# A change to a kernel

A Trainium2 kernel in raw Bass. Each change is traced through the code before it is run; then its result is given, and at the end why.

## The inputs

From the reference program:

~~~python
kernel_name = 'mk_seq_postln_d1_jaxref_r4_b4b142'
~~~

The reference program's inputs, by name, type and shape:

~~~text
L0_attn_x: float32 [1, 4096, 256]
L0_attn_norm_w: float32 [2, 256]
L0_attn_in_proj_w: float32 [2, 1024, 256]
L0_attn_conv_w: float32 [2, 512, 4]
L0_attn_conv_b: float32 [2, 512]
L0_attn_x_proj_w: float32 [2, 48, 512]
L0_attn_dt_w: float32 [2, 512, 16]
L0_attn_dt_b: float32 [2, 512]
L0_attn_A_log: float32 [2, 512, 16]
L0_attn_Dp: float32 [2, 512]
L0_attn_out_w: float32 [2, 256, 512]
L0_ffn_choice_w: float32 [8, 256]
L0_ffn_w1: float32 [8, 256, 512]
L0_ffn_w2: float32 [8, 512, 256]
~~~

## The kernel

This version passes the check below. Parts that the changes do not touch are left out, as marked.

~~~python
from contextlib import ExitStack
import concourse.bass as bass
from concourse import mybir
F32 = mybir.dt.float32
BF16 = mybir.dt.bfloat16
U32 = mybir.dt.uint32
ALU = mybir.AluOpType
ACT = mybir.ActivationFunctionType
AXX = mybir.AxisListType.X
P = 128
T = 4096
D = 256
DK = D // P
E = 512
ET = E // P
N = 16
R = 16
TAPS = 4
BETA = 0.6
EPS = 1e-5
NL = 2
TC = 256
NC = T // TC
GC = NL * NC
# ... lines 25 to 35 stand in the diff
P_NORM = 0
P_CW = P_NORM + DK
# ... lines 38 to 41 left out
NX = 8
CAP = T * 2 // NX
F = 512
FK = F // P
TT = T // P
CG = CAP // P
GRP = 4
NG = TT // GRP
# ... lines 50 to 54 left out
def take_waits(eng, waited):
    eng.sem_inc(waited, 1)
# ... lines 57 to 67 left out
def job_xp(g):
    return JOBS * g + 5
def job_dt(g, i):
    return JOBS * g + 6 + i
def job_u(g, k, b):
    return JOBS * g + (8 + b if k in (0, GC - 1) else (10, 11, 13, 14)[b])
def job_z(g, c, i):
    return JOBS * g + i + (12 if c == GC - 1 else 17)
def build_mamba(nc, ins, seq):
    with ExitStack() as ctx:
        def sb(name, shape, dt=F32):
            return ctx.enter_context(nc.sbuf_tensor(name, shape, dt))
        def ps(name, shape, dt=F32):
            return ctx.enter_context(nc.psum_tensor(name, shape, dt))
        def sem(name):
            return ctx.enter_context(nc.semaphore(name))
        c_dram = nc.dram_tensor("c_rows", [2, NB, N, BT], F32, kind="Internal").ap()
        w_in = sb("w_in", [P, DK, 2 * E])
        w_out = sb("w_out", [P, ET, D])
        w_xp = sb("w_xp", [P, ET, DBC])
        w_dt = sb("w_dt", [DBC, E])
# ... lines 89 to 95 stand in the diff
        ln_ssq = sb("ln_ssq", [P, TJ])
# ... lines 97 to 104 stand in the diff
        eps_col = sb("eps_col", [P, 1])
        one_col = sb("one_col", [P, 1])
        halo = sb("halo", [P, ET, TAPS - 1])
# ... lines 108 to 116 stand in the diff
        wdiag = sb("wdiag", [P, ET, TAPS, P])
        first = sb("first", [P, ET, N])
        hlast = sb("hlast", [P, ET, N])
        y = [sb(f"y{q}", [P, ET, TC]) for q in range(2)]
        xo = sb("xo", [P, TJ, D])
        pv = [ps(f"pv{s}", [P, N, BT]) for s in range(2)]
        pp = [ps(f"pp{s}", [P, 2, TC]) for s in range(2)]
        flat = [t[:].rearrange("p e t -> p (e t)") for t in pp]
# ... lines 125 to 138 stand in the diff
        def chunks(prologue, front, main, post):
            def steady(eng, start):
                with eng.Fori(0, (NC - 4) // 2) as i:
# ... lines 142 to 159 left out
        def starts_layer(c):
            return c % NC == 0
# ... lines 162 to 169 left out
        def _(sp):
# ... lines 171 to 182 left out
            def load_x(g, c):
                if c:
                    sp.wait_ge(s["proj_done"], job_xt(g - 1, c - 1) + 1)
                    take_waits(sp, s["waited_sp"])
                if c <= NC:
                    sp.wait_ge(s["x_copied"], 16)
                if c >= NC:
                    sp.wait_ge(s["xo_stored"], 16 * (g - (NC - 1)))
                    take_waits(sp, s["waited_sp"])
                sp.dma_start(x_in[:], seq[bass.ds(g * TC, TC), :].rearrange(
                    "(j p) d -> p j d", p=P)).then_inc(s["x_loaded"], 16)
            def store_c(g, c):
                q = c % 2
# ... lines 196 to 202 stand in the diff
                sp.wait_ge(s["c_stored"], 16 * g + 16)
                take_waits(sp, s["waited_sp"])
                for b in range(NB):
                    if c:
                        sp.wait_ge(s["p_done"], NU * (g - 1) + (ET - 1) * NB + b + 1)
                        take_waits(sp, s["waited_sp"])
# ... lines 209 to 265 left out
            sp.wait_ge(s["xo_stored"], 16 * GC)
        @block.scalar
        def _(act):
            def prologue():
                act.dma_start(ident[:], ins["ident"]).then_inc(s["ident_loaded"], 16)
                for l in range(NL):
# ... lines 272 to 277 stand in the diff
                        act.activation(wdiag[:, e, k, :], ident[:], ACT.Copy,
                                       scale=prm[l][:, P_CW + e * TAPS + k:P_CW + e * TAPS + k + 1]
                                       ).then_inc(s["diag_set"], 1)
            def set_rates(g, c):
                act.wait_ge(s["rate_loaded"], 16 * NL)
                for l in range(NL):
                    act.activation(rate[l][:], rate[l][:], ACT.Exp).then_inc(s["rate"], 1)
                act.wait_ge(s["rate"], NL)
            def set_next_diag(g, c):
                if c == NC - 2:
                    act.wait_ge(s["proj_done"], job_conv(NC - 1, NC - 1, 1) + 1)
# ... lines 289 to 340 left out
            def z_silu(i):
                def f(g, c):
                    q, slot = c % 2, job_z(0, c, i) % 2
# ... lines 344 to 353 left out
            def conv_out(i):
                def f(g, c):
                    slot = job_conv(0, c, i) % 2
# ... lines 357 to 363 left out
            def xc_silu(g, c):
# ... lines 365 to 369 left out
                act.activation(xc[q][:], t1, ACT.Silu).then_inc(s["xc_done"], 1)
            def keep_xc(g, c):
                if c:
                    act.wait_ge(s["seeded"], ET * g)
                act.activation(xk[:], xc[c % 2][:, ET - 1, :], ACT.Copy).then_inc(s["xk_done"], 1)
            def exp_ln(g, c):
                load_exp_ln(nc, act)
            def dbc_copy(g, c):
# ... lines 378 to 384 stand in the diff
                    act.wait_ge(s["exp_done"], ET * (g - 1))
                act.wait_ge(s["xc_done"], g + 1)
                for i in range(2):
                    j = job_dt(0, i)
                    act.wait_ge(s["proj_done"], job_dt(g, i) + 1)
# ... lines 390 to 394 left out
                    last.then_inc(s["proj_read"], 1)
                act.wait_ge(s["proj_read"], job_dt(g, 1) + 1)
                act.activation(t1, t1, ACT.Exp, scale=-1.0).then_inc(s["exp_neg_done"], 1)
                act.wait_ge(s["exp_neg_done"], g + 1)
                act.activation(t3, t1, ACT.Identity, bias=one_col[:, 0:1]).then_inc(s["one_plus_done"], 1)
            def softplus_ln(g, c):
                act.wait_ge(s["sum_done"], g + 1)
                act.wait_ge(s["one_plus_done"], g + 1)
                act.activation(t1, t3, ACT.Ln).then_inc(s["ln_done"], 1)
            def ut_copy(b):
                def f(g, c):
                    q, j = c % 2, job_u(0, c, b)
# ... lines 407 to 416 stand in the diff
                    if n0 == 0:
                        act.wait_ge(s["dl_done"], g + 1)
                        if c:
                            act.wait_ge(s["nsum_done"], ET * (g - 1) + et + 1)
                    for n in range(n0, n1):
                        ins_ = act.activation(da[et][:, :, n, :], dl[q][:, et, :].rearrange(
                            "p (b t) -> p b t", b=NB), ACT.Exp, scale=rate[c // NC][:, et, n:n + 1])
                    if n1 == N:
                        ins_.then_inc(s["exp_done"], 1)
                        act.wait_ge(s["exp_done"], ET * g + et + 1)
                        act.activation(a0[et][:], da[et][:, :, :, 0], ACT.Copy).then_inc(s["a0_copied"], 1)
                        act.wait_ge(s["a0_copied"], ET * g + et + 1)
                        act.activation(da[et][:, :, :, 0], zcol[:].rearrange("p (b n) -> p b n", b=1).broadcast_to([P, NB, N]),
                                       ACT.Copy).then_inc(s["a_done"], 1)
                return f
            def front(g, c):
# ... lines 433 to 444 left out
                    f(0, 0)
# ... lines 446 to 451 stand in the diff
                     ("own", exps(1, 0, N)),
                     ("own", z_silu(0)),
                     ("own", z_silu(1)),
# ... lines 455 to 461 left out
                     ("own", exps(2, 0, 8)),
                     ("front", softplus_in),
                     ("back", seed(3)),
                     ("own", exps(2, 8, 12)),
                     ("front", softplus_ln),
                     ("own", exps(2, 12, N)),
                     ("pre", xnT_scale),
                     ("own", exps(3, 0, 8)),
# ... lines 470 to 473 left out
                     ("own", exps(3, 8, N)),
                     ("front", ut_copy(0)),
                     ("front", ut_copy(1)),
                     ("front", exps(0, 0, 4)),
                     ("pre", xb_copy(1)),
                     ("pre", halo_keep),
                     ("front", ut_copy(2)),
# ... lines 481 to 487 stand in the diff
                    if there(kind, c):
# ... lines 489 to 496 left out
        def _(pe):
# ... lines 498 to 501 left out
            def ring(job, first):
                if first > 1:
                    pe.wait_ge(s["proj_read"], job - 1)
                return first % 2
            def x_transpose(g, c):
                slot = ring(job_xt(g, c), job_xt(0, c) if c == 0 else 2 + job_xt(0, c) % 2)
# ... lines 508 to 512 left out
                i.then_inc(s["proj_done"], 1)
            def project(slot, q, m0):
                for e in range(2):
                    m = m0 + e * P
                    for k in range(DK):
                        mm = pe.matmul(pp[slot][:, e, :], w_in[:, k, m:m + P], xnT[q][:, k, :],
                                       start=(k == 0), stop=(k == DK - 1))
                mm.then_inc(s["proj_done"], 1)
            def x_part(i):
                def f(g, c):
# ... lines 523 to 528 stand in the diff
                    project(slot, c % 2, 2 * i * P)
                return f
            def conv(et):
                def f(g, c):
                    i, e = divmod(et, 2)
                    slot = job_conv(0, c, i) % 2
                    if starts_layer(c):
# ... lines 536 to 541 stand in the diff
                        mm = pe.matmul(pp[slot][:, e, :], wdiag[:, et, k, :], xb[:, et, k:k + TC],
                                       start=(k == 0), stop=(k == TAPS - 1))
                    if e == 1:
                        mm.then_inc(s["proj_done"], 1)
                return f
            def z_part(i):
                def f(g, c):
# ... lines 549 to 554 stand in the diff
                q, slot = c % 2, ring(job_xp(g), job_xp(0))
                pe.wait_ge(s["xc_done"], g + 1)
                if starts_layer(c):
                    pe.wait_ge(s["w_xp_loaded"], 32 * (c // NC + 1))
                for e in range(ET):
                    mm = pe.matmul(flat[slot][0:DBC, 0:TC], w_xp[:, e, :], xc[q][:, e, :],
                                   start=(e == 0), stop=(e == ET - 1))
# ... lines 562 to 582 stand in the diff
                    q, slot = c % 2, ring(job_u(g, c, b), job_u(0, c, b))
                    if b == 0:
                        pe.wait_ge(s["u_done"], g + 1)
                    else:
# ... lines 587 to 618 stand in the diff
                    pe.wait_ge(s["eighths_added"], 16 * (ET * g + et + 1))
                    for n in range(LEFT):
                        mm = pe.matmul(pY[:, 0:TC], ident[:], da[et][:, :, n, :], start=False,
                                       stop=(n == LEFT - 1), skip_group_check=True)
                    mm.then_inc(s["nsum_done"], 1)
                return f
            def out_proj(j):
                def f(g, c):
                    q = c % 2
                    if j == 0:
# ... lines 629 to 631 left out
                        else:
                            pe.wait_ge(s["moving_done"], NB * (g + (2 if c == GC - 2 else 3)))
                        if c == 0:
                            pe.wait_ge(s["w_out_loaded"], 16)
                    for e in range(ET):
                        mm = pe.matmul(pD[:, j * D:(j + 1) * D], y[q][:, e, j * P:(j + 1) * P],
                                       w_out[:, e, :], start=(e == 0), stop=(e == ET - 1))
                    if j == TJ - 1:
                        mm.then_inc(s["out_done"], 1)
                return f
            def front(g, c):
# ... lines 643 to 652 stand in the diff
                     (0, "back", n_sum(1)),
                     (2, "own", z_part(0)),
                     (3, "own", z_part(1)),
# ... lines 656 to 666 left out
                     (12, "own", n_sum(0)),
                     (13, "pre", x_part(1)),
# ... lines 669 to 674 stand in the diff
                table = slots(items, g, c)
                for u in range(NU):
# ... lines 677 to 679 left out
                if c == NC + 1:
# ... lines 681 to 691 left out
        def _(dve):
# ... lines 693 to 709 left out
            def step_input(g, c):
# ... lines 711 to 713 left out
                if c:
                    dve.wait_ge(s["proj_done"], job_u(g - 1, c - 1, NB - 1) + 1)
                dve.scalar_tensor_tensor(t1, dl[q][:], -U_FLOOR, xc[q][:], ALU.min, ALU.mult
                                         ).then_inc(s["u_done"], 1)
            def moving(b):
                def f(g, c):
                    q = c % 2
                    if b == 0:
# ... lines 722 to 731 stand in the diff
                dve.wait_ge(s["a_done"], ET * g + et + 1)
                if c:
                    dve.wait_ge(s["h_done"], NU * (g - 1) + NB * (et + 1))
# ... lines 735 to 739 left out
            def scan_unit(g, c, u):
# ... lines 741 to 752 left out
                for h in range(N // HN):
                    to = slice(h * half, (h + 1) * half)
# ... lines 755 to 769 left out
            def gate(et):
                def f(g, c):
                    q = c % 2
                    dve.wait_ge(s["nsum_done"], ET * g + et + 1)
                    dve.wait_ge(s["proj_read"], job_z(g, c, 1) + 1)
                    if et == 0 and c >= 2:
                        dve.wait_ge(s["out_done"], g - 1)
                    dve.tensor_tensor(y[q][:, et, :], pY[:, 0:TC], sz[q][:, et, :], ALU.mult
                                      ).then_inc(s["gate_done"], 1)
                return f
            def residual(g, c):
                dve.wait_ge(s["out_done"], g + 1)
                dve.wait_ge(s["xo_loaded"], 16 * (g + 1))
                dve.tensor_tensor(xo[:], pD[:].rearrange("p (j d) -> p j d", j=TJ), xo[:], ALU.add
                                  ).then_inc(s["xo_done"], 1)
# ... lines 785 to 791 stand in the diff
                correction(g, c)
                step_size(g, c)
                step_input(g, c)
                for b in range(NB):
                    moving(b)(g, c)
                first_boundary(g, c, 0)
            items = [(1, "back", gate(1)),
                     (3, "own", zero_carry),
                     (5, "back", gate(2)),
# ... lines 801 to 803 left out
                     (9, "front", step_size),
# ... lines 805 to 814 stand in the diff
                    for f in table.get(u, []):
                        f()
                    scan_unit(g, c, u)
            def post(g, c):
                gate(1)(g, c)
                gate(2)(g, c)
                residual(g - 1, c - 1)
                gate(3)(g, c)
                residual(g, c)
# ... lines 824 to 836 stand in the diff
                et, b = unit(u)
                h = da[et][:, b, :, :].rearrange("p n t -> p (n t)")
                pool.wait_ge(s["h_done"], NU * g + u + 1)
# ... lines 840 to 844 left out
                pool.wait_ge(s["p_done"], NU * g + u + 1)
# ... lines 846 to 848 left out
                to = da[et]
# ... lines 850 to 888 left out
def build_experts(nc, ins, x0, x2, out):
    with ExitStack() as ctx:
        def sb(name, shape, dt=F32):
            return ctx.enter_context(nc.sbuf_tensor(name, shape, dt))
        def ps(name, shape, dt=F32):
            return ctx.enter_context(nc.psum_tensor(name, shape, dt))
        def sem(name):
            return ctx.enter_context(nc.semaphore("m_" + name))
# ... lines 897 to 899 left out
        ident = sb("ident2", [P, P])
# ... lines 901 to 928 left out
        same = sb("same", [P, NX, TT])
        rank = sb("rank", [P, NX, TT])
        again = sb("again", [P, NX, TT])
        slot = sb("slot", [P, NX, TT], U32)
# ... lines 933 to 940 left out
        token = sb("token", [P, NX, CG], U32)
        gate = sb("gate", [P, NX, CG])
# ... lines 943 to 955 left out
        names = (
# ... lines 957 to 960 left out
            "out", "eps", "total_set", "waited_sp", "waited_pool")
# ... lines 962 to 967 stand in the diff
        def group(k):
            return slice(k * GRP, (k + 1) * GRP)
        @block.sync
        def _(sp):
            for k in range(NG):
                sp.dma_start(xs[:, group(k), :], rows(x0, k)).then_inc(x_in[k], 16)
                sp.dma_start(x2s[:, group(k), :], rows(x2, k)).then_inc(x_in[k], 16)
            for k in range(NG):
                sp.wait_ge(s["x1"], k + 1)
                sp.dma_start(rows(table, k), xs[:, group(k), :]).then_inc(s["x1_kept"], 16)
# ... lines 978 to 1051 left out
        def _(pe):
# ... lines 1053 to 1061 left out
            for n in range(TT // 2):
# ... lines 1063 to 1066 left out
                for a in range(2):
                    for c in range(DK):
                        mm = pe.transpose(pX[n % 2][:, a, c, :], xs[:, 2 * n + a, c * P:(c + 1) * P], ident[:])
# ... lines 1070 to 1079 left out
            for n in range(2):
                src = (same, gt)[n]
                pe.wait_ge(s["eq"], n + 1)
                flat = src[:].rearrange("p e t -> p (e t)")
                pe.matmul(pR[:, 0, :], upper[:], flat, start=True, stop=True)
                pe.matmul(pR[:, 1, :], ones[:], flat, start=True, stop=True).then_inc(s["ranked"], 1)
            def make_list(e):
                pe.wait_ge(s["grouped"], e + 1)
                pe.wait_ge(s["hot"], e + 1)
                if e >= 2:
                    pe.wait_ge(s["chosen"], e - 1)
                for t in range(TT):
                    mm = pe.matmul(pL[e % 2], hot_p[e % 2][:, t, :],
                                   hot_val[:, e * TT + t, :, :].rearrange("p g v -> p (g v)"),
                                   start=(t == 0), stop=(t == TT - 1))
                mm.then_inc(s["listed"], 1)
# ... lines 1096 to 1103 stand in the diff
                    elif j >= 2:
                        pe.wait_ge(s["xeT_sb"], e * (CG // 2) + j - 1)
                    for c in range(DK):
                        for a in range(2):
                            flat = pX[j % 2][:].rearrange("p a k c -> p (a k c)")
                            mm = pe.transpose(flat[:, (2 * c + a) * P:(2 * c + a + 1) * P],
                                              xe[q][:, 2 * j + a, c * P:(c + 1) * P], ident[:])
                    mm.then_inc(s["xeT_ps"], 1)
                for h in range(2):
                    pe.wait_ge(s["xeT_sb"], e * (CG // 2) + 2 * (h + 1))
                    for f in range(FK):
# ... lines 1115 to 1119 left out
                        for c in range(DK):
                            mm = pe.matmul(pH[m % 2][:], w1[q][:, c, f * P:(f + 1) * P],
# ... lines 1122 to 1124 left out
            def result(e):
                q = e % 2
                for j in range(CG // 2):
                    if j == 0 or j == 2:
                        pe.wait_ge(s["h_sb"], e * (2 * FK) + FK * (j // 2 + 1))
                    if j >= 2:
                        pe.wait_ge(s["gated"], e * CG + 2 * (j - 1))
                    elif e:
                        pe.wait_ge(s["gated"], e * CG)
                    for a in range(2):
                        g = 2 * j + a
                        for f in range(FK):
                            mm = pe.matmul(pY[j % 2][:, a, :], hT[:, f, g * P:(g + 1) * P], w2[q][:, f, :],
# ... lines 1138 to 1151 stand in the diff
            dve.memset(eps2[:], EPS).then_inc(s["eps"], 1)
            count = [0]
            def link(i):
# ... lines 1155 to 1178 stand in the diff
            dve.wait_ge(s["logit_ps"], TT // 2)
            raw = pN[:, 0:TT * NX].rearrange("p (t e) -> p t e", e=NX)
# ... lines 1181 to 1211 left out
            def ranks(n):
                flat = rank[:].rearrange("p e t -> p (e t)")
# ... lines 1214 to 1237 left out
            def place_in_group(e):
                of = slice(e * TT, (e + 1) * TT)
                sg = slot_g[:, e, :].rearrange("p (t o) -> p t o", o=1).broadcast_to([P, TT, CG])
                link(dve.tensor_tensor(hot_g[:, of, :], iota[:, 0:CG].rearrange("p (o g) -> p o g", o=1)
                                       .broadcast_to([P, TT, CG]), sg, ALU.is_equal))
                dve.tensor_tensor(
                    hot_val[:, of], hot_g[:, of].rearrange("p c (g o) -> p c g o", o=1)
                    .broadcast_to([P, TT, CG, VALS]),
                    val[:, of].rearrange("p c (o v) -> p c o v", o=1).broadcast_to([P, TT, CG, VALS]),
                    ALU.mult).then_inc(s["grouped"], 1)
            def place_in_slot(e):
                if e >= 2:
                    dve.wait_ge(s["listed"], e - 1)
                dve.tensor_tensor(hot_p[e % 2][:], iota[:].rearrange("p (o c) -> p o c", o=1)
                                  .broadcast_to([P, TT, P]),
                                  slot_p[:, e, :].rearrange("p (t o) -> p t o", o=1)
                                  .broadcast_to([P, TT, P]), ALU.is_equal).then_inc(s["hot"], 1)
            def choose(e):
                dve.wait_ge(s["listed"], e + 1)
                link(dve.tensor_copy(lists[:, e].rearrange("p g v -> p (g v)"), pL[e % 2]))
                link(dve.scalar_tensor_tensor(token[:, e, :], lists[:, e, :, 0], float(P), lists[:, e, :, 1],
                                              ALU.mult, ALU.add))
                link(dve.tensor_tensor(gate[:, e, :], lists[:, e, :, 2], lists[:, e, :, 3], ALU.add))
                dve.tensor_tensor(gate[:, e, :], gate[:, e, :], lists[:, e, :, 4], ALU.add
                                  ).then_inc(s["chosen"], 1)
            def weigh(e):
                q = e % 2
                dve.wait_ge(s["chosen"], e + 1)
                if e >= 2:
                    dve.wait_ge(s["added"], (e - 1) * (16 * CG))
                for j in range(CG // 2):
                    dve.wait_ge(s["y_ps"], e * (CG // 2) + j + 1)
                    for a in range(2):
                        g = 2 * j + a
                        dve.tensor_scalar(oe[q][:, g, :], pY[j % 2][:, a, :], gate[:, e, g:g + 1], None,
                                          ALU.mult).then_inc(s["gated"], 1)
            place_in_group(0)
            place_in_slot(0)
# ... lines 1276 to 1297 stand in the diff
            pool.wait_ge(s["x1_kept"], 16 * NG)
            def gather(e):
                q = e % 2
                pool.wait_ge(s["chosen"], e + 1)
                if e >= 2:
                    pool.wait_ge(s["xeT_ps"], (e - 1) * (CG // 2))
# ... lines 1304 to 1310 stand in the diff
                if e:
                    pool.wait_ge(s["added"], e * (16 * CG))
                for g in range(CG):
                    pool.wait_ge(s["gated"], e * CG + g + 1)
                    take_waits(pool, s["waited_pool"])
# ... lines 1316 to 1323 left out
def kernel(**inputs):
    import numpy as np
    import concourse.bacc as bacc
    from concourse.bass_utils import run_bass_kernel_spmd
    a = {k: np.asarray(v) for k, v in inputs.items()}
    def tiles(w):
# ... lines 1330 to 1347 stand in the diff
    place[:, :, 0] = np.arange(TT)[None, :]
    place[:, :, 1] = np.arange(P)[:, None]
    arrays = {
# ... lines 1351 to 1354 left out
        "w_dt": w_dt,
# ... lines 1356 to 1363 stand in the diff
        "place": place,
        "digit": np.broadcast_to(((np.arange(DIG, dtype=np.uint32) + 1) << (BITS - 2))[None, :, None],
# ... lines 1366 to 1373 left out
    ins = {}
    for k, v in arrays.items():
        ins[k] = nc.dram_tensor("in_" + k, v.shape, mybir.dt.from_np(v.dtype), kind="ExternalInput").ap()
# ... lines 1377 to 1382 left out
~~~

## The check

Each version is built for the chip and then run in the instruction-level simulator with its race detector on. The run must end, and the outputs must be finite and agree with the reference within bounds. A version can fail by a data race, a semaphore race, a deadlock, NaN or inf, wrong values, a read of memory that it has not written, or a refusal by the build. The simulator fills memory that was never written with NaN and refuses most reads of bytes that still belong to an earlier tile. The race detector takes semaphore waits and drains, with what follows from them, as order. Queue order serves between TensorE's matmuls and transposes, except in the row-tile case below; on another engine it does not order a compute instruction's write after an earlier compute instruction's read, whatever the distance. It also counts as data races, when nothing orders them, two engines on one PSUM bank and 32-partition quadrant, reads included; two matmuls from different row tiles of one tiling mode into one bank and quadrant; and two Pool instructions in which different Q7 cores both read or both write the same 16 partitions, the cores being counted from each operand's start partition. A wait on an engine's compute instruction covers its earlier compute instructions. Most reads of SBUF or PSUM bytes last written under another tensor's name are refused, padding included.

## Change 1, to the kernel above

~~~diff
--- before.py
+++ after.py
@@ -25,11 +25,17 @@
 BT = 64
 NB = TC // BT
 TJ = TC // P
-KV = BT + 64
+HT = BT // 2
+SPAN = P // 2
+TIME_ROW, MID_ROW = 32, 96
+KU = TIME_ROW + BT
+EDGE = HT + 1
 HN = 8
 NU = ET * NB
 DBC = 96
-B_ROW, C_ROW = 32, 64
+B_ROW, DT_ROW, C_ROW = 32, 64, 80
+PAD = 32
+ROWS = 32
 U_FLOOR = 2.0 ** -80
 JOBS = 14
 LEFT = 2
@@ -89,7 +95,7 @@
         prm = [sb(f"prm{l}", [P, P_ALL]) for l in range(NL)]
         rate = [sb(f"rate{l}", [P, ET, N]) for l in range(NL)]
         ident = sb("ident", [P, P])
-        tri = sb("tri", [BT, BT])
+        tri = sb("tri", [P, EDGE])
         zcol = sb("zcol", [P, 1])
         xk = sb("xk", [P, TC])
         ssq = sb("ssq", [P, TJ])
@@ -97,8 +103,8 @@
         rstd = sb("rstd", [P, TJ])
         x_in = sb("x_in", [P, TJ, D])
         xnT = [sb(f"xnT{q}", [P, DK, TC]) for q in range(2)]
-        tmp1 = sb("tmp1", [P, ET * TC])
-        t1 = tmp1[:, :].rearrange("p (e t) -> p e t", e=ET)
+        tmp1 = sb("tmp1", [P, PAD + ET * TC])
+        t1 = tmp1[:, PAD:PAD + ET * TC].rearrange("p (e t) -> p e t", e=ET)
         tmp3 = sb("tmp3", [P, ET * (TC + TAPS - 1)])
         xb = tmp3[:, :].rearrange("p (e t) -> p e t", e=ET)
         t3 = tmp3[:, 0:ET * TC].rearrange("p (e t) -> p e t", e=ET)
@@ -108,9 +114,9 @@
         xc = [sb(f"xc{q}", [P, ET, TC]) for q in range(2)]
         sz = [sb(f"sz{q}", [P, ET, TC]) for q in range(2)]
         dl = [sb(f"dl{q}", [P, ET, TC]) for q in range(2)]
-        dbc = sb("dbc", [DBC, TC])
-        mv = [[sb(f"mv{q}{b}", [KV, N, BT]) for b in range(NB)] for q in range(2)]
-        ut = [[sb(f"ut{q}{b}", [KV, E]) for b in range(NB)] for q in range(2)]
+        dbc = sb("dbc", [DBC, NB, P])
+        mv = [[sb(f"mv{q}{b}", [P, N, EDGE]) for b in range(NB)] for q in range(2)]
+        ut = [[sb(f"ut{q}{b}", [P, E]) for b in range(NB)] for q in range(2)]
         da = [sb(f"da{e}", [P, NB, N, BT]) for e in range(ET)]
         a0 = [sb(f"a0{e}", [P, NB, N]) for e in range(ET)]
         cb = sb("cb", [P, NB, N * BT])
@@ -125,14 +131,14 @@
         pY = ps("pY", [P, 512])
         pD = ps("pD", [P, 512])
         s = {n: sem("s_" + n) for n in (
-            "x_copied", "const_loaded", "ident_loaded", "carry_loaded", "w_x_loaded", "w_z_loaded", "w_xp_loaded",
+            "x_copied", "const_loaded", "ident_loaded", "w_x_loaded", "w_z_loaded", "w_xp_loaded",
             "w_out_loaded", "rate_loaded", "ln_ssq_done", "rstd_done", "rate", "zeroed", "x_loaded",
             "xn_done", "halo_done", "proj_done", "proj_read", "ut_zeroed",
             "xc_done", "exp_neg_done", "one_plus_done", "correction_done", "ln_done", "sum_done",
             "dl_done", "u_done", "bT_done", "moving_done", "c_stored", "exp_done", "a0_copied",
             "a_done", "v_done", "first_done", "add_done", "scan_done", "h_done", "p_done",
             "nsum_done", "gate_done", "out_done", "xo_loaded", "xo_done", "xo_stored", "sq_done",
-            "halo_set", "padded", "sum_open", "diag_set", "waited_sp", "waited_pe",
+            "halo_set", "padded", "one_set", "v_half_done", "mid_done", "mid_read", "sum_open", "diag_set", "waited_sp", "waited_pe",
             "waited_pool", "quarters_added", "halves_added", "eighths_added", "xk_done", "seeded")}
         cb_loaded = [sem(f"cb_loaded{b}") for b in range(NB)]
         block = ctx.enter_context(nc.Block())
@@ -196,7 +202,7 @@
                 sp.wait_ge(s["proj_read"], job_xp(g) + 1)
                 take_waits(sp, s["waited_sp"])
                 sp.dma_start(c_dram[q].rearrange("b n t -> n b t"),
-                             dbc[C_ROW:C_ROW + N, :].rearrange("n (b t) -> n b t", b=NB)
+                             dbc[C_ROW:C_ROW + N, :, TIME_ROW:KU]
                              ).then_inc(s["c_stored"], 16)
             def load_c(g, c):
                 q = c % 2
@@ -272,6 +278,13 @@
                     act.dma_start(prm[l][:], ins["prm"][l]).then_inc(s["ident_loaded"], 16)
                 load_exp_ln(nc, act)
                 act.wait_ge(s["zeroed"], 1)
+                act.wait_ge(s["ident_loaded"], 16 * (1 + NL))
+                act.wait_ge(s["padded"], 2 * NB + 2)
+                for to in (0, MID_ROW):
+                    act.activation(dbc[B_ROW:B_ROW + N, :, to:to + N],
+                                   ident[B_ROW:B_ROW + N, B_ROW:B_ROW + N].rearrange("p (o n) -> p o n", o=1
+                                                                               ).broadcast_to([N, NB, N]),
+                                   ACT.Copy).then_inc(s["one_set"], 1)
             def set_diag(l):
                 for e in range(ET):
                     for k in range(TAPS):
@@ -378,7 +391,8 @@
                 act.wait_ge(s["proj_done"], job_xp(g) + 1)
                 if c:
                     act.wait_ge(s["c_stored"], 16 * g)
-                act.activation(dbc[:], flat[job_xp(0) % 2][0:DBC, 0:TC], ACT.Copy).then_inc(s["proj_read"], 1)
+                act.activation(dbc[:, :, TIME_ROW:KU], flat[job_xp(0) % 2][0:DBC, 0:TC].rearrange(
+                    "p (b t) -> p b t", b=NB), ACT.Copy).then_inc(s["proj_read"], 1)
             def softplus_in(g, c):
                 q = c % 2
                 if c:
@@ -407,10 +421,21 @@
                     if b == 0 and c >= 2:
                         act.wait_ge(s["v_done"], NU * (g - 1))
                     act.wait_ge(s["proj_done"], job_u(g, c, b) + 1)
-                    rows = BT if b == 0 and starts_layer(c) else BT + N
-                    act.activation(ut[q][b][0:rows, :], flat[j % 2][0:rows, :], ACT.Copy
-                                   ).then_inc(s["proj_read"], 1)
-                return f
+                    if b == 0 and starts_layer(c):
+                        act.activation(ut[q][b][TIME_ROW:SPAN, :], flat[j % 2][TIME_ROW:SPAN, :], ACT.Copy)
+                        i = act.activation(ut[q][b][SPAN:KU, :], flat[j % 2][SPAN:KU, :], ACT.Copy)
+                    else:
+                        i = act.activation(ut[q][b][0:KU, :], flat[j % 2][0:KU, :], ACT.Copy)
+                    if b:
+                        i = act.activation(ut[q][b - 1][MID_ROW:MID_ROW + N, :], flat[j % 2][MID_ROW:MID_ROW + N, :],
+                                           ACT.Copy)
+                    i.then_inc(s["proj_read"], 1)
+                return f
+            def mid_copy(g, c):
+                q, j = c % 2, job_u(0, c, NB - 1)
+                act.wait_ge(s["mid_done"], g + 1)
+                act.activation(ut[q][NB - 1][MID_ROW:MID_ROW + N, :], flat[j % 2][MID_ROW:MID_ROW + N, :], ACT.Copy
+                               ).then_inc(s["mid_read"], 1)
             def exps(et, n0, n1):
                 def f(g, c):
                     q = c % 2
@@ -446,6 +471,7 @@
                 for b in range(NB):
                     exps(0, b * (N // NB), (b + 1) * (N // NB))(0, 0)
                     ut_copy(b)(0, 0)
+                mid_copy(0, 0)
                 for f in (xnT_scale, halo_front, xb_copy(0), xb_copy(1), halo_keep, conv_out(0)):
                     f(1, 1)
             items = [("front", conv_out(1)),
@@ -481,7 +507,9 @@
                      ("front", exps(0, 4, 10)),
                      ("front", ut_copy(3)),
                      ("own", seed(1)),
-                     ("front", exps(0, 10, N)),
+                     ("front", exps(0, 10, 13)),
+                     ("front", mid_copy),
+                     ("front", exps(0, 13, N)),
                      ("pre", conv_out(0))]
             def main(g, c):
                 for kind, f in items:
@@ -523,6 +551,8 @@
                     j = job_x(0, c, i)
                     slot = ring(job_x(g, c, i), j if c == 0 else 2 + j % 2)
                     if i == 0:
+                        if c == 1:
+                            pe.wait_ge(s["mid_read"], 1)
                         pe.wait_ge(s["proj_read"], job_xt(g, c) + 1)
                         if starts_layer(c):
                             pe.wait_ge(s["w_x_loaded"], 16 * (c // NC + 1))
@@ -536,6 +566,8 @@
                         pe.wait_ge(s["diag_set"], ET * TAPS * (c // NC) + TAPS * (et + 1))
                     if e == 0:
                         ring(job_conv(g, c, i), 2 + slot)
+                        if i == 1 and c >= 2:
+                            pe.wait_ge(s["mid_read"], g)
                         pe.wait_ge(s["halo_done"], g + 1)
                         pe.wait_ge(s["proj_read"], job_x(g, c, i) + 1)
                     for k in range(TAPS):
@@ -549,6 +581,8 @@
                     if i == 0 and starts_layer(c):
                         pe.wait_ge(s["w_z_loaded"], 16 * (c // NC + 1))
                     slot = ring(job_z(g, c, i), job_z(0, c, i))
+                    if i == 1 and c == GC - 1:
+                        pe.wait_ge(s["mid_read"], g + 1)
                     project(slot, c % 2, E + 2 * i * P)
                 return f
             def x_proj(g, c):
@@ -562,21 +596,23 @@
                 mm.then_inc(s["proj_done"], 1)
             def dt_proj(g, c):
                 pe.wait_ge(s["proj_read"], job_xp(g) + 1)
-                for i in range(2):
-                    slot = ring(job_dt(g, i), job_dt(0, i))
-                    for e in range(2):
-                        m = (2 * i + e) * P
-                        mm = pe.matmul(pp[slot][:, e, :], w_dt[:, m:m + P], dbc[:],
+                slots_ = [ring(job_dt(g, i), job_dt(0, i)) for i in range(2)]
+                for e in range(2):
+                    for i in range(2):
+                        m, r = (2 * i + e) * P, i * DT_ROW
+                        mm = pe.matmul(pp[slots_[i]][:, e, :].rearrange("p (b t) -> p b t", b=NB), w_dt[r:r + ROWS, m:m + P], dbc[r:r + ROWS, :, TIME_ROW:KU],
                                        start=True, stop=True)
-                    mm.then_inc(s["proj_done"], 1)
+                        if e == 1:
+                            mm.then_inc(s["proj_done"], 1)
             def b_transpose(g, c):
                 pe.wait_ge(s["proj_read"], job_xp(g) + 1)
                 if c >= 3:
                     pe.wait_ge(s["xo_done"], g - 2)
                 take_waits(pe, s["waited_pe"])
+                if c == 0:
+                    pe.wait_ge(s["one_set"], 2)
                 for b in range(NB):
-                    mm = pe.transpose(pD[0:BT, b * DBC:(b + 1) * DBC], dbc[:, b * BT:(b + 1) * BT],
-                                      ident[0:DBC, 0:DBC])
+                    mm = pe.transpose(pD[:, b * DBC:(b + 1) * DBC], dbc[:, b, :], ident[0:DBC, 0:DBC])
                 mm.then_inc(s["bT_done"], 1)
             def u_block(b):
                 def f(g, c):
@@ -587,32 +623,47 @@
                         pe.wait_ge(s["moving_done"], NB * g + b)
                     take_waits(pe, s["waited_pe"])
                     for e in range(ET):
-                        mm = pe.transpose(flat[slot][0:BT, e * P:(e + 1) * P], t1[:, e, b * BT:(b + 1) * BT],
-                                          ident[:])
+                        at = PAD + e * TC + b * BT
+                        mm = pe.transpose(flat[slot][0:KU, e * P:(e + 1) * P], tmp1[:, at - TIME_ROW:at + BT], ident[:])
                     if b or not starts_layer(c):
                         from_q, from_b = (q, b - 1) if b else (1 - q, NB - 1)
                         pe.wait_ge(s["proj_read"], (job_u(g, c, b - 1) if b else job_u(g - 1, c - 1, NB - 1)) + 1)
-                        mm = pe.matmul(flat[slot][BT:BT + N, :], mv[from_q][from_b][:, :, BT - 1],
+                        if b == 1 and c == NC:
+                            pe.wait_ge(s["ut_zeroed"], 1)
+                        mm = pe.matmul(flat[slot][0:N, :], mv[from_q][from_b][:, :, HT],
                                        ut[from_q][from_b][:], start=True, stop=True)
+                        if b:
+                            mm = pe.matmul(flat[slot][MID_ROW:MID_ROW + N, :], mv[q][b - 1][0:SPAN, :, HT - 1],
+                                           ut[q][b - 1][0:SPAN, :], start=True, stop=True)
                     mm.then_inc(s["proj_done"], 1)
                 return f
+            def mid_state(g, c):
+                q, slot = c % 2, job_u(0, c, NB - 1) % 2
+                pe.wait_ge(s["moving_done"], NB * (g + 1))
+                pe.wait_ge(s["proj_read"], job_u(g, c, NB - 1) + 1)
+                take_waits(pe, s["waited_pe"])
+                pe.matmul(flat[slot][MID_ROW:MID_ROW + N, :], mv[q][NB - 1][0:SPAN, :, HT - 1],
+                          ut[q][NB - 1][0:SPAN, :], start=True, stop=True).then_inc(s["mid_done"], 1)
             def v_unit(g, c, u):
                 q = c % 2
                 et, b = unit(u)
-                if u == 0 and c == 0:
-                    pe.wait_ge(s["carry_loaded"], 16 * (2 * NB))
-                    pe.wait_ge(s["padded"], 2 * NB)
-                if u == 0 and c == NC:
-                    pe.wait_ge(s["ut_zeroed"], 1)
                 if et == 0:
-                    pe.wait_ge(s["proj_read"], job_u(g, c, b) + 1)
+                    if b < NB - 1:
+                        pe.wait_ge(s["proj_read"], job_u(g, c, b + 1) + 1)
+                    else:
+                        pe.wait_ge(s["mid_read"], g + 1)
                     pe.wait_ge(s["moving_done"], NB * g + b + 1)
-                for h in range(N // HN):
-                    if c or u >= 2:
-                        pe.wait_ge(s["scan_done"], 2 * NU * g + 2 * u - 3 + h)
-                    mm = pe.matmul(pv[u % 2][:, h * HN:(h + 1) * HN, :], ut[q][b][:, et * P:(et + 1) * P],
-                                   mv[q][b][:, h * HN:(h + 1) * HN, :], start=True, stop=True)
-                mm.then_inc(s["v_done"], 1)
+                if c or u >= 2:
+                    pe.wait_ge(s["scan_done"], 2 * NU * g + 2 * u - 2)
+                def part(k, h):
+                    rows, to = slice(k * SPAN, (k + 1) * SPAN), slice(h * HN, (h + 1) * HN)
+                    return pe.matmul(pv[u % 2][:, to, k * HT:(k + 1) * HT], ut[q][b][rows, et * P:(et + 1) * P],
+                                     mv[q][b][rows, to, 0:HT], start=True, stop=True)
+                part(0, 0)
+                part(1, 1).then_inc(s["v_half_done"], 1)
+                pe.wait_ge(s["v_half_done"], NU * g + u + 1)
+                part(0, 1)
+                part(1, 0).then_inc(s["v_done"], 1)
             def n_sum(et):
                 def f(g, c):
                     pe.wait_ge(s["seeded"], ET * g + et + 1)
@@ -643,10 +694,10 @@
                 for f in (x_transpose, x_part(0), x_part(1), conv(0), conv(1), conv(2), conv(3), x_proj, dt_proj,
                           b_transpose):
                     f(g, c)
-                pe.wait_ge(s["carry_loaded"], 16 * (2 * NB))
-                pe.wait_ge(s["padded"], 2 * NB)
+                pe.wait_ge(s["padded"], 2 * NB + 2)
                 for b in range(NB):
                     u_block(b)(g, c)
+                mid_state(g, c)
                 for f in (x_transpose, x_part(0), x_part(1), conv(0), conv(1), conv(2)):
                     f(g + 1, 1)
             items = [(0, "front", conv(3)),
@@ -669,6 +720,7 @@
                      (13, "front", u_block(2)),
                      (14, "front", u_block(3)),
                      (14, "pre", conv(0)),
+                     (15, "front", mid_state),
                      (15, "pre", conv(1)),
                      (15, "pre", conv(2))]
             def main(g, c):
@@ -722,10 +774,10 @@
                         dve.wait_ge(s["bT_done"], g + 1)
                         if c >= 2:
                             dve.wait_ge(s["v_done"], NU * (g - 1))
-                    bT = pD[0:BT, b * DBC + B_ROW:b * DBC + B_ROW + N]
-                    dve.tensor_tensor(mv[q][b][0:BT, :, :],
-                                      tri[:].rearrange("p (o t) -> p o t", o=1).broadcast_to([BT, N, BT]),
-                                      bT.rearrange("p (n o) -> p n o", o=1).broadcast_to([BT, N, BT]),
+                    bT = pD[:, b * DBC + B_ROW:b * DBC + B_ROW + N]
+                    dve.tensor_tensor(mv[q][b][:],
+                                      tri[:].rearrange("p (o t) -> p o t", o=1).broadcast_to([P, N, EDGE]),
+                                      bT.rearrange("p (n o) -> p n o", o=1).broadcast_to([P, N, EDGE]),
                                       ALU.mult).then_inc(s["moving_done"], 1)
                 return f
             def first_boundary(g, c, et):
@@ -785,7 +837,7 @@
             def zero_carry(g, c):
                 if c == NC - 1:
                     dve.wait_ge(s["v_done"], NU * (NC - 1))
-                    dve.memset(ut[0][0][BT:KV, :], 0.0).then_inc(s["ut_zeroed"], 1)
+                    dve.memset(ut[0][0][0:TIME_ROW, :], 0.0).then_inc(s["ut_zeroed"], 1)
             def front(g, c):
                 dve.wait_ge(s["const_loaded"], 16)
                 softplus_sum(g, c)
@@ -805,10 +857,10 @@
                      (9, "back", gate(3)),
                      (10, "front", step_input),
                      (11, "front", moving(0)),
-                     (12, "front", moving(1)),
-                     (13, "own", gate(0)),
-                     (13, "front", moving(2)),
-                     (14, "front", moving(3))]
+                     (11, "front", moving(1)),
+                     (12, "front", moving(2)),
+                     (12, "front", moving(3)),
+                     (13, "own", gate(0))]
             def main(g, c):
                 table = slots(items, g, c)
                 for u in range(NU):
@@ -824,13 +876,12 @@
             chunks(lambda: None, front, main, post)(dve)
         @block.gpsimd
         def _(pool):
+            pool.memset(dbc[:], 0.0).then_inc(s["padded"], 1)
+            pool.memset(tmp1[:, 0:PAD], 0.0).then_inc(s["padded"], 1)
             for q in range(2):
                 for b in range(NB):
-                    pool.dma_start(mv[q][b][BT:KV, :, :], ins["carry"]).then_inc(s["carry_loaded"], 16)
-            for q in range(2):
-                for b in range(NB):
-                    pool.memset(ut[q][b][BT:KV, :], 0.0).then_inc(s["padded"], 1)
-            pool.wait_ge(s["padded"], 2 * NB)
+                    pool.memset(ut[q][b][:], 0.0).then_inc(s["padded"], 1)
+            pool.wait_ge(s["padded"], 2 * NB + 2)
             pool.wait_ge(s["w_out_loaded"], 16)
             pool.dma_start(seq[0:T, :], ins["x"]).then_inc(s["x_copied"], 16)
             def times_c(g, c, u):
@@ -962,6 +1013,7 @@
         s = {n: sem(n) for n in names}
         x_in = [sem(f"x_in{k}") for k in range(NG)]
         fin_in = [sem(f"fin_in{k}") for k in range(NG)]
+        pair_in = [sem(f"pair_in{j}") for j in range(CG // 2)]
         block = ctx.enter_context(nc.Block())
         def rows(ap, k):
             return ap[bass.ds(k * (GRP * P), GRP * P), :].rearrange("(j p) d -> p j d", p=P)
@@ -1096,8 +1148,11 @@
             def hidden(e):
                 q = e % 2
                 for j in range(CG // 2):
+                    if e == 0:
+                        pe.wait_ge(pair_in[j], 32)
+                    elif j == 0:
+                        pe.wait_ge(s[f"gathered{q}"], ((e - 1) // 2 + 1) * (16 * CG))
                     if j == 0:
-                        pe.wait_ge(s[f"gathered{q}"], (e // 2 + 1) * (16 * CG))
                         pe.wait_ge(s[f"weights{q}"], (e // 2 + 1) * 32)
                         if e:
                             pe.wait_ge(s["xeT_sb"], e * (CG // 2))
@@ -1138,14 +1193,10 @@
                                            start=(f == 0), stop=(f == FK - 1))
                     mm.then_inc(s["y_ps"], 1)
             make_list(0)
-            make_list(1)
             for e in range(NX):
                 hidden(e)
-                if e == 0:
-                    make_list(2)
-                    make_list(3)
-                elif e + 3 < NX:
-                    make_list(e + 3)
+                if e + 1 < NX:
+                    make_list(e + 1)
                 result(e)
         @block.vector
         def _(dve):
@@ -1155,24 +1206,28 @@
                 count[0] += 1
                 i.then_inc(s["chain"], 1)
                 dve.wait_ge(s["chain"], count[0])
-            def scales(k):
+            def statistics(k):
                 at = k % NG * GRP
                 for j in range(at, at + GRP):
                     dve.bn_stats(stats[:, j, :], xs[:, j, :]).then_inc(s["stat"], 1)
                 for j in range(GRP):
                     dve.wait_ge(s["stat"], GRP * k + j + 1)
                     dve.bn_aggr(mv_[:, at + j, :], stats[:, at + j, :]).then_inc(s["aggr"], 1)
+            def scales(k):
                 dve.wait_ge(s["sqrt"], k + 1)
-                to = slice(at, at + GRP)
+                to = group(k % NG)
                 dve.reciprocal(rs[:, to], rs[:, to]).then_inc(s["recip"], 1)
                 dve.wait_ge(s["recip"], k + 1)
                 dve.scalar_tensor_tensor(nb[:, to], mv_[:, to, 0], -1.0, rs[:, to], ALU.mult, ALU.mult
                                          ).then_inc(s["scaled"], 1)
-            for k in range(NG):
+            def add_up(k):
                 dve.wait_ge(x_in[k], 32)
                 to = group(k)
                 dve.tensor_tensor(xs[:, to, :], xs[:, to, :], x2s[:, to, :], ALU.add).then_inc(s["add"], 1)
                 dve.wait_ge(s["add"], k + 1)
+            for k in range(NG):
+                add_up(k)
+                statistics(k)
                 scales(k)
             def over_e(v):
                 return v.rearrange("p (t o) -> p t o", o=1).broadcast_to([P, TT, NX])
@@ -1276,22 +1331,23 @@
             for e in range(1, 4):
                 place_in_group(e)
             choose(0)
+            for j in range(CG // 2):
+                dve.wait_ge(pair_in[j], 32)
             place_in_slot(1)
-            for e in range(4, 7):
+            for e in range(4, NX):
                 place_in_group(e)
             choose(1)
-            place_in_slot(2)
-            place_in_group(7)
-            choose(2)
-            place_in_slot(3)
-            choose(3)
             for e in range(NX):
                 weigh(e)
-                if e + 4 < NX:
-                    place_in_slot(e + 4)
-                    choose(e + 4)
+                if e + 2 < NX:
+                    place_in_slot(e + 2)
+                    choose(e + 2)
+            dve.wait_ge(fin_in[0], 16)
+            statistics(NG)
             for k in range(NG):
-                dve.wait_ge(fin_in[k], 16)
+                if k + 1 < NG:
+                    dve.wait_ge(fin_in[k + 1], 16)
+                    statistics(NG + k + 1)
                 scales(NG + k)
         @block.gpsimd
         def _(pool):
@@ -1304,7 +1360,7 @@
                 take_waits(pool, s["waited_pool"])
                 for g in range(CG):
                     pool.indirect_dma_start(xe[q][:, g, :], None, table, bass.IndirectOffsetOnAxis(
-                        ap=token[:, e, g:g + 1], axis=0)).then_inc(s[f"gathered{q}"], 16)
+                        ap=token[:, e, g:g + 1], axis=0)).then_inc(s[f"gathered{q}"] if e else pair_in[g // 2], 16)
             def scatter(e):
                 q = e % 2
                 pool.wait_ge(s["total_set"], 16 * NG)
@@ -1330,18 +1386,24 @@
         return w.reshape(w.shape[0], -1, P, w.shape[2]).transpose(0, 2, 1, 3)
     x_proj = a["L0_attn_x_proj_w"].transpose(0, 2, 1)
     w_xp = np.zeros((NL, E, DBC), np.float32)
-    for to, part in ((0, 0), (B_ROW, R), (C_ROW, R + N)):
+    for to, part in ((0, 0), (B_ROW, R), (DT_ROW, 0), (C_ROW, R + N)):
         w_xp[:, :, to:to + N] = x_proj[:, :, part:part + N]
     w_dt = np.zeros((NL, DBC, E), np.float32)
-    w_dt[:, 0:R, :] = a["L0_attn_dt_w"].transpose(0, 2, 1)
+    for r in (0, DT_ROW):
+        w_dt[:, r:r + R, :] = a["L0_attn_dt_w"].transpose(0, 2, 1)
     per_channel = [a["L0_attn_norm_w"].reshape(NL, DK, P).transpose(0, 2, 1),
                    a["L0_attn_conv_w"].reshape(NL, ET, P, TAPS).transpose(0, 2, 1, 3).reshape(NL, P, -1)]
     per_channel += [a[k].reshape(NL, ET, P).transpose(0, 2, 1)
                     for k in ("L0_attn_conv_b", "L0_attn_dt_b", "L0_attn_Dp")]
-    steps = np.arange(BT)
+    steps = np.arange(HT)
     lag = steps[None, :] - steps[:, None]
-    carry = np.zeros((KV - BT, N, BT), np.float32)
-    carry[np.arange(N), np.arange(N), :] = BETA ** (steps + 1.0)
+    within = np.where(lag >= 0, -BETA ** np.maximum(lag, 0).astype(np.float64), 0.0)
+    tri = np.zeros((P, EDGE))
+    for carry, time in ((0, TIME_ROW), (MID_ROW, SPAN)):
+        tri[carry:carry + N, 0:HT] = BETA ** (steps + 1.0)
+        tri[time:time + HT, 0:HT] = within
+    tri[0:N, HT] = BETA ** float(BT)
+    tri[TIME_ROW:KU, HT] = -BETA ** (BT - 1.0 - np.arange(BT))
     again = np.ones((P, NX, TT), np.float32)
     again[:, :, 0] = 0.0
     place = np.empty((P, TT, 2), np.float32)
@@ -1356,8 +1418,7 @@
         "prm": np.concatenate(per_channel, axis=2),
         "a_log": a["L0_attn_A_log"].reshape(NL, ET, P, N).transpose(0, 2, 1, 3),
         "ident": np.eye(P, dtype=np.float32),
-        "tri": np.where(lag >= 0, -BETA ** np.maximum(lag, 0).astype(np.float64), 0.0).astype(np.float32),
-        "carry": carry,
+        "tri": tri.astype(np.float32),
         "upper": np.triu(np.ones((P, P), np.float32)),
         "ones": np.ones((P, P), np.float32),
         "iota": np.broadcast_to(np.arange(P, dtype=np.float32), (P, P)),
~~~

### Trace

1. Hunks in order.
- Constants: KU=96, SPAN=64, MID_ROW=96, EDGE=33, DT_ROW=64, C_ROW=80.
- `tri` is [128,33]. `tmp1` gains 32 leading columns. `dbc` is [96,4,128]. `mv` is [128,16,33] and `ut` is [128,512].
- Semaphores: `carry_loaded` goes; `one_set`, `v_half_done`, `mid_done`, `mid_read` and `pair_in[j]` come.
- `store_c` and the ACT prologue (unit columns in `dbc`), `dbc_copy`, `ut_copy` and the new `mid_copy`.
- PE: waits in `x_part`, `conv` and `z_part`; row-tiled `dt_proj`; wider `b_transpose` and `u_block`; new `mid_state`; `v_unit` in quarters.
- DVE: `moving` on 128 partitions and placed earlier, `zero_carry` on rows 0:32. Pool memsets.
- Experts: per-pair gather waits, list order, `statistics` split from `scales`. Host: `w_xp`, `w_dt`, `tri`.

2. Algebra. `dbc` columns 0:16 and 96:112 of rows 32:48 hold a unit matrix, columns 32:96 hold time, the rest is zero. After the transpose, `mv` row n' (0..15) is δ·BETA^(t+1). Rows 32..63 are the first 32 steps, rows 64..95 the second 32, and rows 96..111 the mid state's carry. Column 32 gives BETA^64 and -BETA^(63-k), the state at the block end. Column 31 over rows 0:64 gives the state after 32 steps. Rows 0:64 feed times 0..31 and rows 64:128 feed times 32..63. The values agree.

3. Do rows 16..31 of `ut` spoil anything? The transpose starts at `at - TIME_ROW`, so rows 0..31 hold older `t1` columns, or the pad for e=0, b=0. The lowest address is 0. Rows 0..15 are replaced by the carry matmul; rows 16..31 meet zeros in `mv`. Pool zeroes the pad, and PE waits `padded` 2·4+2=10, the number of memsets. Rows 96..111 of the previous `ut` meet zeros in column 32 and are finite (memset or old state). This closes.

4. First writes of `dbc`. ACT waits for `padded` 10 and `ident_loaded` 48 before the unit columns; PE waits `one_set` 2 before the transpose. `dbc_copy` touches only columns 32:96. The ACT operands start at 32, and both sides of the copy are [16,4,16].

5. `dt_proj`: w_dt rows 0:32 against dbc 0:32, and rows 64:96 against 64:96. Host rows 64..79 hold dt, and 80..95 are zero against C. Could two row tiles share a bank? Jobs 6 and 7 give slots 0 and 1; JOBS=14 is even, so row tile 0 always writes `pp[0]` and row tile 64 always `pp[1]`. `proj_done` rises on i=0, then i=1; the Trainium skill's TensorE page states that matmuls complete in program order. Ring waits for both slots come first, and the second covers the read of job 5.

6. `v_unit`: `pv` is 4096 bytes, so h=0 is its first bank and h=1 its second. part(0,0) writes bank 0 from rows 0:64; part(1,1) writes bank 1 from rows 64:128. Then `v_half_done` ≥ 16g+u+1 is awaited, which covers both. part(0,1) goes to bank 1 and part(1,0) to bank 0. Different row tiles may not share a bank at once, as the Trainium skill's PSUM page says; the wait closes that. The next unit uses the other pair of banks. Unit u+2 waits `scan_done` 32g+2(u+2)-2, both scans of unit u. Each part has 256 output columns and accumulates nothing.

7. Mid matmul and its bank. In `u_block(b)` the transpose covers partitions 0:96 and the mid matmul 96:112, both before `proj_done`, and `ut_copy` reads both before one `proj_read`. `mid_state` waits `proj_read` for job_u 3, so it writes only after ACT has left the slot.

8. Who writes that slot before `mid_copy` ends?
- Chunk 0: job 11, slot 1. Next come x_transpose (12, slot 0) and x_part(0) (13, slot 1), which waits `mid_read` 1.
- Chunk 1: u3 is job 28, slot 0. conv(0) and conv(1) use job 29, slot 1; conv(2) is job 30, slot 0, and waits `mid_read` ≥ g=2, chunks 0 and 1.
- Chunk 31: offset 11, slot 1. z_part(0) has offset 12, slot 0; z_part(1) offset 13, slot 1, waits `mid_read` g+1.
All three cases close.

9. `ut` hazards. ACT writes `ut[q][b-1][96:112]` after `proj_done` of job_u b, so after the full-height read. `v_unit` waits `proj_read` of job_u b+1, or `mid_read` for b=3. u_block(0) of the next chunk reads `ut[..][3]` in full; PE has already passed the `mid_read` wait in conv(2), or in x_part for c=1. Reuse two chunks later is held by `v_done` NU·(g-1).

10. Layer start. At c=16, q=0, `zero_carry` clears rows 0:32 of `ut[0][0]` after `v_done` 240. ACT copies 32:64 and 64:96 separately, each with a legal start. u_block(1) waits `ut_zeroed` before reading; v_unit comes later in PE's stream.

11. Can the new waits close a cycle? conv(2) waits for mid_copy, which follows seed(1) and exps(0,10,13) on ACT. The wait inside seed is left out; its natural source is gate(0) on DVE at unit 13, fed by n_sum(0) on PE at 12, before PE's unit 15. mid_state needs moving(3), at DVE unit 12, and ut_copy(3), ahead of mid_copy. No cycle shows.

12. `moving`: one PSUM input, one SBUF input, 128 partitions. `pD` uses 4·96=384 columns, inside its bank. The `xo_done` and out_proj guards stand. Space falls: each `mv` goes from 4096 to 2112 bytes, while dbc gains 1024 and tmp1 128.

13. Experts. CG=8. Expert 0 raises pair_in[j] by 2·16=32, awaited in full. gathered0 now starts with e=2: threshold (1//2+1)·128=128; e=3 gives 256 on gathered1, its second use; e=4 gives 256 on gathered0. Correct.

14. List order. DVE: choose(0), pair waits, place_in_slot(1), choose(1), which needs listed 2, made after hidden(0). hidden(0) needs only pair_in, weights and ACT. weigh(0) needs result(0), after make_list(1). Then choose(2) needs make_list(2) after hidden(1), which needs gather(1), released by chosen 2. Pool's loop is left out, but gather(e+2) before or after scatter(e) both progress. make_list(7) follows hidden(6), and choose(7) follows weigh(5).

15. `statistics(NG+k+1)` runs before `scales(NG+k)`. Its groups of `stats` and `mv_` are disjoint from k's, and stat, aggr and recip counts keep their sequence. fin_in[k+1] is waited before its bn_stats. First-pass reads lie behind long waited chains.

16. Forecast. No fault was found. The riskiest new access is ACT's `mid_copy` read of quadrant 3 against the next PE writer of that slot, closed by `pe.wait_ge(s["mid_read"], g)` in conv and its two edge cases; the crossed banks of `v_unit` are closed by `v_half_done`. What remains open is only in omitted lines, such as seed's waits and other uses of `tmp1`. A pass is expected.

Verdict before the run: it passes the check (chance of passing: 85 in 100).

### Result

The version passed the check. It also gave the right result on a Trainium2 chip.

## Why change 1 passed

A near version failed with a data race:

~~~text
PsumBankConflict: PSUM bank conflict (core 0): PE WRITE(pv0) and the earlier PE WRITE(pv0) both use PSUM bank 0, partitions 0-31, and nothing orders them: the earlier instruction is PE instruction #90 and engine PE is only synchronized with PE instructions through #77. PSUM collision: two Tensor Engine matmuls from different row tiles (stationary operands at SBUF partitions 0 and 64, tiling mode 64x128) write the same PSUM bank quadrant (partitions 0-127 and 0-127) without ordering. The PE array runs different row tiles of one tiling mode concurrently; on trn2 this is NRT error 1004 (PSUM_COLLISION) at 4 or more fp32 columns per matmul and silently wrong sums at 1-2 columns.
[cut]
~~~

From that version to this one:

~~~diff
--- before.py
+++ after.py
@@ -139,5 +139,5 @@
             "a_done", "v_done", "first_done", "add_done", "scan_done", "h_done", "p_done",
             "nsum_done", "gate_done", "out_done", "xo_loaded", "xo_done", "xo_stored", "sq_done",
-            "halo_set", "padded", "one_set", "mid_done", "mid_read", "sum_open", "diag_set", "waited_sp", "waited_pe",
+            "halo_set", "padded", "one_set", "v_half_done", "mid_done", "mid_read", "sum_open", "diag_set", "waited_sp", "waited_pe",
             "waited_pool", "quarters_added", "halves_added", "eighths_added", "xk_done", "seeded")}
         cb_loaded = [sem(f"cb_loaded{b}") for b in range(NB)]
@@ -642,4 +642,5 @@
                 pe.wait_ge(s["moving_done"], NB * (g + 1))
                 pe.wait_ge(s["proj_read"], job_u(g, c, NB - 1) + 1)
+                take_waits(pe, s["waited_pe"])
                 pe.matmul(flat[slot][MID_ROW:MID_ROW + N, :], mv[q][NB - 1][0:SPAN, :, HT - 1],
                           ut[q][NB - 1][0:SPAN, :], start=True, stop=True).then_inc(s["mid_done"], 1)
@@ -655,9 +656,13 @@
                 if c or u >= 2:
                     pe.wait_ge(s["scan_done"], 2 * NU * g + 2 * u - 2)
-                for k, h in ((0, 0), (1, 1), (1, 0), (0, 1)):
+                def part(k, h):
                     rows, to = slice(k * SPAN, (k + 1) * SPAN), slice(h * HN, (h + 1) * HN)
-                    mm = pe.matmul(pv[u % 2][:, to, k * HT:(k + 1) * HT], ut[q][b][rows, et * P:(et + 1) * P],
-                                   mv[q][b][rows, to, 0:HT], start=True, stop=True)
-                mm.then_inc(s["v_done"], 1)
+                    return pe.matmul(pv[u % 2][:, to, k * HT:(k + 1) * HT], ut[q][b][rows, et * P:(et + 1) * P],
+                                     mv[q][b][rows, to, 0:HT], start=True, stop=True)
+                part(0, 0)
+                part(1, 1).then_inc(s["v_half_done"], 1)
+                pe.wait_ge(s["v_half_done"], NU * g + u + 1)
+                part(0, 1)
+                part(1, 0).then_inc(s["v_done"], 1)
             def n_sum(et):
                 def f(g, c):
~~~

The easiest place to break is `v_unit`. `pv[u % 2]` takes 16·64·4 = 4096 bytes, so each `h` owns one 2 KiB bank. Both row tiles must write each bank: `k` = 0 reads stationary rows 0:64, and `k` = 1 reads rows 64:128. Disjoint columns do not help. The skill's PSUM page and the message both say that matmuls from different row tiles of one tiling mode need ordering on one bank and quadrant. The matmul queue does not supply it.

The near version issued `((0, 0), (1, 1), (1, 0), (0, 1))` with no wait. Its message names `pv0`, bank 0, row tiles 0 and 64, and PE synchronized only through #77 while the earlier write is #90. The pair is likely (0,0) and (1,0) of one unit.

Here `part(1, 1)` increments `v_half_done`, and `pe.wait_ge(s["v_half_done"], NU * g + u + 1)` stands before `part(0, 1)` and `part(1, 0)`. A wait on `part(1, 1)` covers the earlier `part(0, 0)`, so both bank crossings are ordered. Reuse by unit u+2 needs `scan_done` at 32g+2u+2, both scans of unit u. `dt_proj` avoids the hazard differently: each row tile keeps its own `pp` bank. This version also gave the right result on the chip; the near version on a chip is not run.

The trace in hindsight. The forecast was right. Step 6 decided it: it put both row tiles in each `pv` bank and closed the crossing with `v_half_done`. Step 5 did the same for `dt_proj` by separate banks. Step 10 places the clearing at c=16, but `zero_carry` runs it at `c == NC - 1`, which is 15, in preparation for chunk 16. Step 8's first two cases rest on x_transpose, `job_x` and `job_conv` numbers whose definitions are left out. Step 11 guessed the wait in `seed`, step 14 considered two orders for Pool's loop, which is left out, and step 15 leaned on unnamed waited chains. The pass settles, for the simulator, the open doubts about `seed` and other uses of `tmp1`; the chip run adds a right result there.

To carry over. When a matmul is split into row tiles, list the PSUM bank and quadrant of each part, and require a semaphore wait or an explicit drain wherever two different row tiles of one tiling mode meet in one, even on disjoint columns.
